# A change to a kernel

A Trainium2 kernel in raw Bass. Each change is traced through the code before it is run; then its result is given, and at the end why.

## The inputs

From the reference program:

~~~python
kernel_name = 'mk_recurrent_d1_jaxref_r8_c8ed87'
_drawn_inputs = setup_inputs
def setup_inputs(seed: int=0):
    np.random.seed(seed)
    _w = jnp.asarray
    def _L0_attn_setup():
        import jax, jax.numpy as jnp
        import numpy as np
        EMBED = 512
        H = 32
        KV = 8
        D = EMBED // H
        REP = H // KV
        def _rope(t, cos, sin):
            t = t.reshape(*t.shape[:-1], 2, D // 2)
            t1, t2 = (t[..., 0, :], t[..., 1, :])
            return jnp.concatenate([t1 * cos - t2 * sin, t1 * sin + t2 * cos], axis=-1)
        key = jax.random.key(seed)
        ks = jax.random.split(key, 7)
        B, S = (1, 256)
        x = jax.random.normal(ks[0], (B, S, EMBED), dtype=jnp.float32)
        wq = jax.random.normal(ks[1], (EMBED, EMBED), dtype=jnp.float32) * 0.02
        bq = jax.random.normal(ks[2], (EMBED,), dtype=jnp.float32) * 0.02
        wk = jax.random.normal(ks[3], (EMBED, KV * D), dtype=jnp.float32) * 0.02
        bk = jax.random.normal(ks[4], (KV * D,), dtype=jnp.float32) * 0.02
        wv = jax.random.normal(ks[5], (EMBED, KV * D), dtype=jnp.float32) * 0.02
        bv = jax.random.normal(ks[6], (KV * D,), dtype=jnp.float32) * 0.02
        return {'x': x, 'wq': wq, 'bq': bq, 'wk': wk, 'bk': bk, 'wv': wv, 'bv': bv}
    _L0_attn_in = _L0_attn_setup()
    def _L0_ffn_setup():
        import jax, jax.numpy as jnp
        import numpy as np
        C_CLAMP = 0.5
        EPS = 1e-06
        key = jax.random.key(seed)
        ks = jax.random.split(key, 6)
        B_, S, D, O, R, E = (4, 256, 512, 512, 16, 8)
        x = jax.random.normal(ks[0], (B_, S, D), dtype=jnp.float32)
        W = jax.random.normal(ks[1], (O, D), dtype=jnp.float32) * (1.0 / np.sqrt(D))
        b = jax.random.normal(ks[2], (O,), dtype=jnp.float32) * 0.01
        A = jax.random.normal(ks[3], (E, D, R), dtype=jnp.float32) * (1.0 / np.sqrt(D))
        Bm = jax.random.normal(ks[4], (E, R, O), dtype=jnp.float32) * (1.0 / np.sqrt(R))
        p_scores = jax.random.uniform(ks[5], (E,), dtype=jnp.float32)
        return {'x': x, 'W': W, 'b': b, 'A': A, 'B': Bm, 'p_scores': p_scores}
    _L0_ffn_in = _L0_ffn_setup()
    _d = {'L0_attn_x': _L0_attn_in['x'], 'L0_attn_wq': _L0_attn_in['wq'], 'L0_attn_bq': _L0_attn_in['bq'], 'L0_attn_wk': _L0_attn_in['wk'], 'L0_attn_bk': _L0_attn_in['bk'], 'L0_attn_wv': _L0_attn_in['wv'], 'L0_attn_bv': _L0_attn_in['bv'], 'L0_ffn_W': _L0_ffn_in['W'], 'L0_ffn_b': _L0_ffn_in['b'], 'L0_ffn_A': _L0_ffn_in['A'], 'L0_ffn_B': _L0_ffn_in['B'], 'L0_ffn_p_scores': _L0_ffn_in['p_scores']}
    _x0 = _d['L0_attn_x']
    _d['L0_attn_x'] = jax.random.normal(jax.random.fold_in(jax.random.key(seed), 1), (1, 1024, 512), dtype=_x0.dtype)
    del _x0
    return _d
def setup_inputs(seed=0):
    import zlib
    import numpy as np
    out = dict(_drawn_inputs(seed))
    spreads = {}
    factors = {'L0_attn_wq': 8.0,
     'L0_attn_bq': 8.0,
     'L0_attn_wk': 8.0,
     'L0_attn_bk': 8.0,
     'L0_attn_wv': 4.183,
     'L0_ffn_W': 2.852,
     'L0_ffn_b': 25.559,
     'L0_ffn_A': 5.79,
     'L0_ffn_B': 5.755,
     'L0_ffn_p_scores': 8.0,
     'L0_attn_bv': 4.493}
    for name, (base, spread) in spreads.items():
        noise = np.random.default_rng([zlib.crc32(name.encode()), seed]).standard_normal(out[name].shape)
        drawn = base * np.exp(spread * noise) if base else spread * noise
        out[name] = jnp.asarray(drawn.astype(out[name].dtype))
    for name, factor in factors.items():
        out[name] = (out[name] * factor).astype(out[name].dtype)
    return out
~~~

## The kernel

This version passes the check below. Parts that the changes do not touch are left out, as marked.

~~~python
from contextlib import ExitStack
import numpy as np
import concourse.bass as bass
from concourse import mybir
from concourse.alu_op_type import AluOpType as ALU
F32 = mybir.dt.float32
BF16 = mybir.dt.bfloat16
F32R = mybir.dt.float32r
ACT = mybir.ActivationFunctionType
AX = mybir.AxisListType
P = 128
S = 1024
E = 512
H, KV = 32, 8
D = E // H
REP = H // KV
NT = S // P
NE = E // P
HALF = S // 2
TH = NT // 2
CHUNKS = H // KV
RANK = 128
PARTS, PART_BUFS, FIRST = 2, 3, 3
Q_SLOTS = (0, 0, 1)
K_SLOTS = (0, 1, 0)
ROWS = 64
KR = D * len(Q_SLOTS)
KM = KR + 2
SLOT_DMAS = 2 * len(Q_SLOTS)
VC = 32
PB = 4
ROW_ORDER = [j // 2 + (D // 2) * (j % 2) for j in range(D)]
PARTNER = [i ^ 4 for i in range(32)]
C_CLAMP, EPS_LN, EPS_M = 0.5, 1e-5, 1e-6
PJ = ([("xT", t, "act") for t in range(4)]
      + [("k", 0, "dve"), ("xT", 4, "act"), ("xT", 5, "act"), ("q", (0, 0), "dve"), ("xT", 6, "act"), ("xT", 7, "act"),
         ("k", 1, "dve"), ("q", (0, 1), "dve")]
# ... lines 38 to 46 stand in the diff
        PJ += [("m", _i, "act")] + ([("m", _i + 1, "act")] if _i == 2 else [])
    PJ += [(_kind, _i, "act" if (_kind, _i) == ("u", 1) else "dve")]
    if (_kind, _i) == ("z", 0):
        PJ += [("max0", 0, "act")]
PJ_AT = {(kind, i): n for n, (kind, i, _) in enumerate(PJ)}
def emptied(n):
    who = PJ[n][2]
    return who, sum(w == who for _, _, w in PJ[:n + 1])
ST_PER, SM_PER = 66, 66
MAX1_AT, MAX0_AT = 9, 41
OUT1_AT, OUT0_AT = 18, 50
LOWEST = -3.0e38
BURST, LAG = 3, 2
BURSTS = -(-REP * NT // BURST)
BLOCKS = 2 + 3 * (NT - 2) // 2
CUTS = ((0, 0, 384), (0, 384, HALF), (1, 0, 256), (1, 256, HALF))
assert BLOCKS == BURSTS
def st_score(g, s, h):
    i = 4 * s + h
    return ST_PER * g + i + (i >= MAX1_AT) + (i >= MAX0_AT)
def st_max1(g):
    return ST_PER * g + MAX1_AT
def st_max0(g):
    return ST_PER * g + MAX0_AT + 1
def block_parts(b):
    if b in (0, BLOCKS - 1):
        return [(0 if b == 0 else NT - 1, 0, HALF)]
    two, third = (b - 1) // 3, (b - 1) % 3
    return [(1 + 2 * two + kt, a, z) for kt, a, z in ((CUTS[0],), CUTS[1:3], CUTS[3:])[third]]
def blocks_through(g, s):
    kt = s % NT
    return 2 * BLOCKS * g + BLOCKS * (s // NT) + (1 + (3 * kt + 1) // 2 if kt < NT - 1 else BLOCKS)
def sm_base(g):
    return 64 + SM_PER * g
def sm_score(g, j):
    return sm_base(g) + j + (1 if j >= OUT1_AT else 0) + (1 if j >= OUT0_AT else 0)
def sm_out1(g):
    return sm_base(g) + OUT1_AT
def sm_out0(g):
    return sm_base(g) + OUT0_AT + 1
LAST = KV - 1
PAIRED = (0, 2, 1, 3)
LAST_RING, LAST_MAX1 = 4, 8
BANK_C, BANK_Z, BANK_M = 2, (3, 0), 1
LAST_BANK_M = (4, "out1", 5, 6, "out0", 7, "tail")
SPLITS = {4: ((0, 1), (2,)), 5: ((3, 4), ()), 6: ((5, 6), (7, 8, 9))}
PIECE_U, PIECE_B = 2 * NE, 2 * NE + 1
PART_PAIRS = ((0, 0), (0, 1), (1, 0))
LATE_UNITS = {0: [(4, 0), (4, 1), (4, 2)], 1: [(4, 3), (4, NE), (5, 0)], 2: [(5, 1), (5, 2), (5, 3)],
              3: [(5, NE), (6, 0), (6, 1)], 4: [(6, 2), (6, 3), (6, NE)], 5: [(7, 0), (7, 1), (7, 2)],
              6: [(7, 3), (7, NE)]}
def last_score(s, k):
    i = 4 * s + k
    return i + (i >= LAST_MAX1)
def last_values(s):
    return 2 * BLOCKS * LAST + (s // 2 + 1 if s < 2 * NT - 2 else s - NT + 2)
def build(nc, x, wq, wk, wv, biases, bv, wT, b, A, B, p_sc, cosT, sinT, ident, identb, ones, out):
    ctx = ExitStack()
    with ctx:
        def sb(name, shape, dt=F32):
            return ctx.enter_context(nc.sbuf_tensor(name, shape, dt))
        def sem(name):
            return ctx.enter_context(nc.semaphore(name))
        with nc.sbuf_tensor("x_high_parts", [P, 2 * NE * HALF], F32R) as x_high_parts:
            pass
        x_sb = sb("x_sb", [P, NT, E])
        n_parts = PART_BUFS * PARTS * HALF
        wq_at = 2 * S + 4 * HALF
        with nc.sbuf_tensor("in_front_of_wq", [P, wq_at], F32):
            with nc.sbuf_tensor("wq_high", [P, NE, E], F32R) as wq_high:
                pass
        arena = sb("arena", [P, n_parts + 2 * HALF * 2 + NE * E + 2 * S])
        probs = arena[:, 0:PB * REP * HALF].rearrange("p (b h n) -> p b h n", b=PB, h=REP)
        def piece(start, *shape):
            letters = "abcd"[:len(shape)]
            return arena[:, start:start + int(np.prod(shape))].rearrange(
                f"p ({' '.join(letters)}) -> p {' '.join(letters)}", **dict(zip(letters, shape)))
# ... lines 124 to 270 left out
        halves = [(kind, i) for kind, i, _ in PJ if kind in "kq"]
# ... lines 272 to 294 left out
        def _(sp):
# ... lines 296 to 318 left out
            def low_rows():
                for n in (0, *range(2, len(halves))):
# ... lines 321 to 332 left out
            first_rows(halves.index(("q", (0, 0))), 0)
            for n, (kind, i) in enumerate(halves):
# ... lines 335 to 338 left out
                if n == len(halves) - 2:
# ... lines 340 to 400 left out
        def _(pool):
# ... lines 402 to 438 left out
                pool.wait_ge(sin_mul, n + 1)
                pool.tensor_tensor(rotated_at(n), rotated_at(n), swp[:, n % 2, :], ALU.add).then_inc(rotated, 1)
            def low_part(n):
                pool.wait_ge(part1, n + 1)
                pool.tensor_tensor(part(n, 1), rotated_at(n), part(n, 0).bitcast(F32),
                                   ALU.subtract).then_inc(part2, 1)
            def low_of_tokens(hh):
                pool.wait_ge(x_high_done, hh + 1)
                for c in range(NE):
                    pool.tensor_tensor(x_low[:, hh, c, :], xT[:, hh, c, :], x_high[:, hh, c, :].bitcast(F32),
                                       ALU.subtract).then_inc((x_low0_done, x_low1_done)[hh], 1)
            def maxima(half, count, filled, emptied_by):
                if count <= 2:
                    pool.wait_ge(sm_free, filled)
                else:
                    pool.wait_ge(max_both, filled)
                if emptied_by is not None:
                    pool.wait_ge(*emptied_by)
                pool.tensor_tensor(maxp[:, half, 0:16], row_top[:, half, :], consts[:, 3:4].broadcast_to((P, 16)),
                                   ALU.add).then_inc(max_hi, 1)
                pool.wait_ge(max_hi, count)
                pool.tensor_tensor(maxp[:, half, 16:32], row_top[:, half, :], maxp[:, half, 0:16],
                                   ALU.subtract).then_inc(max_parts, 1)
            rope_sum(0)
            for n in range(len(halves) - 2):
                low_part(n)
                if (halves[n]) == ("k", 1):
                    pool.tensor_tensor(difference, rotated_at(0), rotated_at(n), ALU.subtract).then_inc(diff_done, 1)
                if halves[n] == ("q", (0, 1)):
                    pool.wait_ge(pj_full, PJ_AT["rows of d", 0] + 1)
                    pool.wait_ge(wq_put, 2 * CHUNKS)
                    low_columns(2)
                    low_columns(3)
                    pool.wait_ge(a_high_done, 1)
                    pool.tensor_tensor(a_low[:, :, :], A_sb[:, :, :], a_high.bitcast(F32),
                                       ALU.subtract).then_inc(a_low_done, 1)
                    pool.wait_ge(pj_full, PJ_AT["q", (1, 0)] + 1)
                    low_of_tokens(0)
                if halves[n] == ("q", (1, 0)):
                    pool.wait_ge(pj_full, PJ_AT["q", (1, 1)] + 1)
                    low_of_tokens(1)
                if halves[n] == ("q", (1, 1)):
                    for k, c in enumerate((0, 1)):
                        pool.wait_ge(wT_high_done, 3 + k)
                        pool.tensor_tensor(by_columns(wT_low_parts[:, c, :]), by_columns(wT_sb[:, c, :]),
                                           wT_high(c).bitcast(F32), ALU.subtract).then_inc(wT_low_pool, 1)
                    pool.wait_ge(b_high_done, 1)
                    pool.tensor_tensor(b_low[:, :], B_sb[:, :], b_high[:, :].bitcast(F32),
                                       ALU.subtract).then_inc(b_low_done, 1)
                if halves[n] == ("q", (2, 0)):
                    maxima(0, 1, 32, None)
                if n < len(halves) - 3:
                    rope_sum(n + 1)
                if (halves[n]) == ("k", 1):
                    pool.wait_ge(diff_hi, 1)
                    pool.tensor_tensor(difference_part(1), difference, difference_part(0).bitcast(F32),
                                       ALU.subtract).then_inc(diff_lo, 1)
            def split(n):
                rope_sum(n)
                low_part(n)
            def gamma(t):
                pool.wait_ge(norm_done, 2 * t + (3 if t == 2 else 2))
                pool.tensor_tensor(gam[:, t, :], norms[:, t, :], consts[:, 1:2].broadcast_to((P, 2)),
                                   ALU.pow).then_inc(pow_step, 1)
                pool.wait_ge(pow_step, 4 * t + 1)
                pool.tensor_scalar(gam[:, t, 1:2], gam[:, t, 1:2], EPS_M, None, ALU.add).then_inc(pow_step, 1)
                pool.wait_ge(pow_step, 4 * t + 2)
                pool.tensor_tensor(gam[:, t, 1:2], gam[:, t, 1:2], consts[:, 2:3], ALU.pow).then_inc(pow_step, 1)
                pool.wait_ge(pow_step, 4 * t + 3)
                pool.tensor_tensor(gam[:, t, 0:1], gam[:, t, 0:1], gam[:, t, 1:2], ALU.mult).then_inc(pow_step, 1)
                pool.wait_ge(pow_step, 4 * t + 4)
                pool.tensor_scalar(gam[:, t, 0:1], gam[:, t, 0:1], C_CLAMP, 1.0, ALU.mult,
                                   ALU.min).then_inc(gamma_done, 1)
            def group_values(g):
                cols = slice(g * D, (g + 1) * D)
                if g >= 2:
                    pool.wait_ge(pv_done, 2 * BLOCKS * (g - 1))
                pool.tensor_tensor(vg[:, g % 2, :, 0:D], v_sb[:, :, cols],
                                   bv_sb[:, cols].unsqueeze(1).broadcast_to((P, NT, D)), ALU.add).then_inc(v_ready, 1)
            gamma(0)
            split(len(halves) - 2)
            gamma(1)
            split(len(halves) - 1)
            pool.wait_ge(pj_dve, emptied(PJ_AT["v", 1])[1])
            pool.wait_ge(bv_in, 16)
            group_values(0)
            maxima(1, 2, 64, None)
            def first_sum(t):
                pool.wait_ge(gamma_done, t + 1)
                pool.wait_ge(pj_act, emptied(PJ_AT["m", t])[1])
                pool.tensor_scalar(m_sb[:, t % 3, :], m_sb[:, t % 3, :], gam[:, t, 0:1], None,
                                   ALU.mult).then_inc(m_scaled, 1)
                pool.wait_ge(m_scaled, {2: 1, 3: 3}[t])
                pool.tensor_tensor(z_sb[:, t, :], z_sb[:, t, :], m_sb[:, t % 3, :], ALU.add).then_inc(gate_in, 1)
            def first_gate(t):
                pool.wait_ge(gate_tanh, t + 1)
                pool.tensor_scalar(m_sb[:, t % 3, :], m_sb[:, t % 3, :], 1.0, None, ALU.add).then_inc(m_scaled, 1)
                pool.wait_ge(m_scaled, {1: 2, 2: 4, 3: 5}[t])
                pool.tensor_tensor(z_sb[:, t, :], z_sb[:, t, :], m_sb[:, t % 3, :], ALU.mult).then_inc(gate_done, 1)
            gamma(2)
            first_sum(2)
            first_gate(1)
            gamma(3)
            first_sum(3)
            first_gate(2)
            def scale_turned(n, to):
                came = turned.rearrange("p (t h c) -> p t h c", t=TH, h=REP)
                sums = rsum[:, :].rearrange("p (t h) -> p t h", t=TH)
                pool.wait_ge(turned_out, n + 1)
                pool.tensor_tensor(sums, came[:, :, :, D], consts[:, 2:3].unsqueeze(2).broadcast_to((P, TH, REP)),
                                   ALU.pow).then_inc(sums_inv, 1)
                pool.wait_ge(sums_inv, n + 1)
                pool.tensor_tensor(to.rearrange("p t (h d) -> p t h d", h=REP), came[:, :, :, 0:D],
                                   sums.unsqueeze(3).broadcast_to((P, TH, REP, D)), ALU.mult).then_inc(heads_scaled, 1)
            def finish(g, half, n, gate_at):
                pool.wait_ge(heads_scaled, 2 * g + half + 1)
                cols = bass.ds(g * (REP * D), REP * D)
                ts = slice(half * TH, (half + 1) * TH)
                pool.tensor_tensor(gated[:, :, :], scaled[:, :, :], gate_at[:, :, cols],
                                   ALU.mult).then_inc(heads_gated, 1)
                pool.wait_ge(heads_gated, n + 1)
                pool.tensor_tensor(x_sb[:, ts, cols], x_sb[:, ts, cols], gated[:, :, :],
                                   ALU.add).then_inc(group_done, 1)
            def split_late(n):
                if n < NE:
                    pool.tensor_copy(late_part(n, 0), x_high[:, 1, n, :]).then_inc(late_high, 1)
                    pool.tensor_copy(late_part(n, 1), x_low[:, 1, n, :]).then_inc(late_low, 1)
                    return
                if n == NE:
                    pool.wait_ge(ffn_in, 80)
                pool.tensor_copy(late_part(n, 0), late_piece(n)).then_inc(late_high, 1)
                pool.wait_ge(late_high, n + 1)
                pool.tensor_tensor(late_part(n, 1), late_piece(n), late_part(n, 0).bitcast(F32),
                                   ALU.subtract).then_inc(late_low, 1)
            def step(g, first=False):
                early, later = SPLITS.get(g, ((), ()))
                if not first:
                    group_values(g)
                    if early:
                        pool.wait_ge(pv_done, 2 * BLOCKS * g)
                    for n in early:
                        split_late(n)
                    scale_turned(2 * g - 1, late_heads[:, :, (g - 1) * (REP * D):g * (REP * D)])
                maxima(0, 2 * g + 3, 2 * g + 1,
                       (pj_full, PJ_AT["max0", 0] + 1) if first else (st_full, st_max0(g - 1) + 1))
                if first:
                    first_gate(3)
                for n in later:
                    split_late(n)
                scale_turned(2 * g, scaled[:, :, :])
                if first:
                    pool.wait_ge(gate_done, TH)
                    for t in range(TH):
                        pool.wait_ge(x_in[t], 32)
                finish(g, 0, g, z_sb)
                maxima(1, 2 * g + 4, 2 * g + 2, (st_full, st_max1(g) + 1))
            step(0, first=True)
            for g in range(1, LAST):
                step(g)
            def add_late(t):
                pool.wait_ge(gate_done, t + 1)
                pool.wait_ge(x_in[t], 32)
                held = late_heads[:, t - TH, 0:LATE]
                pool.tensor_tensor(held, held, late_gate[:, t - TH, 0:LATE], ALU.mult).then_inc(late_scaled, 1)
# ... lines 603 to 615 left out
        def _(act):
# ... lines 617 to 625 left out
                    hh = t // (NT - 1)
                    act.wait_ge(pj_act, (hh + 1) * TH)
                    act.wait_ge(xn_done, (hh + 1) * TH)
                    act.activation(x_high[:, hh], xT[:, hh], ACT.Copy).then_inc(x_high_done, 1)
            def cast(n):
                act.wait_ge(rotated, n + 1)
                if n == FIRST + PART_BUFS:
                    act.wait_ge(first_put[1], 48)
                if n >= FIRST + PART_BUFS:
                    act.wait_ge(stacked[n - PART_BUFS], 16 * SLOT_DMAS)
                act.activation(part(n, 0), rotated_at(n), ACT.Copy).then_inc(part1, 1)
            def put_k(what, i):
                e = PJ_AT[what, i]
                act.wait_ge(pj_full, e + 1)
                rows = slice(i * ROWS, i * ROWS + KR)
                act.activation(k_first[rows, :], pj(e)[rows, :], ACT.Copy).then_inc(pj_act, 1)
            def put_q():
                for h in range(REP):
                    e = PJ_AT["rows of q", h]
                    act.wait_ge(pj_full, e + 1)
                    act.activation(qA[0:ROWS + KR, 0, 0, h, :], pj(e)[0:ROWS + KR, :], ACT.Copy).then_inc(pj_act, 1)
            def keep_u(hh):
                e = PJ_AT["u", hh]
                act.wait_ge(a_in, 32)
                act.wait_ge(pj_full, e + 1)
                act.activation(u_high_part[:, :] if hh == 0 else uT[:, HALF:S], pj(e), ACT.Copy,
                               scale=p_sb[:, 0:1]).then_inc(u_high_done if hh == 0 else pj_act, 1)
            def first_relu(e):
                act.wait_ge(sm_full, 2 * e + 1)
                if e >= 2:
                    act.wait_ge(sm_free, 2 * (e - 1))
                act.activation(relus[:, e % 2, :], sm[:, 2 * e % 4, :], ACT.Relu).then_inc(relu_done, 1)
            def gate_tanh_of(t):
                act.wait_ge(gate_in, t + 1)
                act.activation(m_sb[:, t % 3, :], dense(t), ACT.Tanh, scale=0.5).then_inc(gate_tanh, 1)
            def square_of_m(t, norms_in):
                n = PJ_AT["m", t]
                act.wait_ge(pj_full, n + 1)
                if t == 2:
                    act.wait_ge(pj_full, PJ_AT["m", TH - 1] + 1)
                if t >= 3:
                    act.wait_ge(gate_done, t - 2)
                if t >= 1:
                    act.wait_ge(norm_done, norms_in)
                act.activation(junk[:, 1, :], pj(n), ACT.Square,
                               accum_out=norms[:, t, 1:2]).then_inc(norm_done, 1)
                act.activation(m_sb[:, t % 3, :], pj(n), ACT.Copy).then_inc(pj_act, 1)
            def square_of_z(t):
                if t == TH - 1:
                    act.wait_ge(dense3_free, 1)
                    act.wait_ge(norm_done, 2 * t + 1)
                else:
                    act.wait_ge(pj_dve, emptied(PJ_AT["z", t])[1])
                act.activation(junk[:, 0, :], z_sb[:, t, :], ACT.Square,
                               accum_out=norms[:, t, 0:1]).then_inc(norm_done, 1)
            def squares(t):
                square_of_m(t, 2 * t)
                square_of_z(t)
            for n in range(3):
                cast(n)
            put_q()
            act.wait_ge(diff_done, 1)
            act.activation(difference_part(0), difference, ACT.Copy).then_inc(diff_hi, 1)
            cast(3)
            put_k("rows of k", 1)
            put_k("rows of d", 0)
            def high_of_wT(c):
                act.wait_ge(ffn_in, 48)
                act.wait_ge(wq_low_done, 4)
                act.wait_ge(pj_full, PJ_AT["q", (1, 1)] + 1)
                act.activation(wT_high(c), by_columns(wT_sb[:, c, :]), ACT.Copy).then_inc(wT_high_done, 1)
            entry, waiting = 0, None
            for kind, i, rows in MIXED:
                if kind == "v":
                    cast(waiting)
                    waiting = None
                if (kind, i) == ("z", 2):
# ... lines 703 to 709 stand in the diff
                        high_of_wT(WT_HIGH[kind, i, r])
                    if (kind, i, r) == B_HIGH:
                        act.activation(b_high[:, :], B_sb[:, :], ACT.Copy).then_inc(b_high_done, 1)
                    first_relu(entry)
                    entry += 1
                    if (kind, i, r) == ("q", (1, 0), 1):
# ... lines 716 to 726 stand in the diff
                    keep_u(i)
                if kind == "z" and i != 2:
                    squares(i)
                if (kind, i) == ("z", 0):
                    act.wait_ge(pj_full, PJ_AT["max0", 0] + 1)
                    act.activation(maxT[:, 0, :], pj(PJ_AT["max0", 0]).bitcast(BF16)[0:32, 0:P],
                                   ACT.Copy).then_inc(pj_act, 1)
            def evacuate(blocks, half, free):
                act.wait_ge(pv_done, blocks)
                if free is not None:
                    act.wait_ge(*free)
                act.activation(heads[half], oT[:, :], ACT.Copy).then_inc(heads_out, 1)
            def copy_turned(n, at):
                act.wait_ge(sm_full, at + 1)
                act.wait_ge(heads_scaled, n)
                act.activation(turned, sm[:, at % 4, :], ACT.Copy).then_inc(turned_out, 1)
            def step(g, first=False):
                for s in range(16):
                    for h in range(REP):
                        if 4 * s + h == OUT1_AT and not first:
                            copy_turned(2 * g - 1, sm_out1(g))
                        if 4 * s + h == OUT0_AT:
                            copy_turned(2 * g, sm_out0(g))
                        if 4 * s + h == MAX1_AT:
                            act.wait_ge(st_full, st_max1(g) + 1)
                            if not first:
                                act.wait_ge(max_in, 16 * 2 * g)
                            act.activation(maxT[:, 1, :], st[:, st_max1(0) % 3, :].bitcast(BF16)[0:32, 0:P],
                                           ACT.Copy).then_inc(st_free, 1)
                        if 4 * s + h == MAX0_AT:
                            act.wait_ge(st_full, st_max0(g) + 1)
                            act.wait_ge(max_in, 16 * (2 * g + 1))
                            act.activation(maxT[:, 0, :], st[:, st_max0(0) % 3, :].bitcast(BF16)[0:32, 0:P],
                                           ACT.Copy).then_inc(st_free, 1)
                        act.wait_ge(st_full, st_score(g, s, h) + 1)
                        if h == 0 and not (first and s < PB):
                            act.wait_ge(pv_done, blocks_through(g, s - PB) if s >= PB
                                        else blocks_through(g - 1, s - PB + 16))
                        if first and h == 0 and s == 0:
                            act.wait_ge(sin_mul, len(halves))
                        if first and h == 0 and s == 1:
                            act.wait_ge(part2, len(halves))
                        if first and h == 0 and s == 2:
                            act.wait_ge(dense3_full, 1)
                        if first and h == 0 and s == 3:
                            act.wait_ge(stacked[len(halves) - 1], 16 * SLOT_DMAS)
                        act.activation(probs[:, s % PB, h, :], st[:, st_score(0, s, h) % 3, :], ACT.Exp,
                                       scale=float(D) ** -0.5).then_inc(st_free, 1)
                        if first and (s, h) == (0, 2):
                            square_of_z(2)
                        if first and (s, h) == (2, 1):
                            square_of_z(3)
                        if first and (s, h) in ((1, 1), (5, 3), (8, 3)):
                            gate_tanh_of({1: 1, 5: 2, 8: 3}[s])
                        if (s, h) == (1, 1) and not first:
                            evacuate(blocks_through(g - 1, 2 * NT - 1), 1, (sm_full, sm_out1(g - 1) + 1))
                        if (s, h) == (9, 1):
                            evacuate(blocks_through(g, NT - 1), 0, None if first else (sm_full, sm_out0(g - 1) + 1))
            step(0, first=True)
            for g in range(1, LAST):
                step(g)
            for s in range(2 * NT):
                if 4 * s == LAST_MAX1:
                    act.wait_ge(last_full, LAST_MAX1 + 1)
                    act.wait_ge(max_in, 16 * 2 * LAST)
                    act.activation(maxT[:, 1, :], last_bank(LAST_MAX1).bitcast(BF16)[0:32, 0:P],
                                   ACT.Copy).then_inc(last_free, 1)
                act.wait_ge(pv_done, last_values(s - PB) if s >= PB else blocks_through(LAST - 1, s - PB + 2 * NT))
                for k, h in enumerate(PAIRED):
                    act.wait_ge(last_full, last_score(s, k) + 1)
                    act.activation(probs[:, s % PB, h, :], last_bank(last_score(s, k)), ACT.Exp,
                                   scale=float(D) ** -0.5).then_inc(last_free, 1)
                if s == 1:
                    evacuate(2 * BLOCKS * LAST, 1, (sm_full, sm_out1(LAST - 1) + 1))
                if s == NT + 1:
                    evacuate(last_values(NT - 1), 0, (sm_full, sm_out0(LAST - 1) + 1))
                if s in (7, 10, 13):
                    gate_tanh_of({7: 4, 10: 5, 13: 6}[s])
            gate_tanh_of(7)
            evacuate(last_values(2 * NT - 1), 1, (m_full, LAST_BANK_M.index("out1") + 1))
        @block.vector
        def _(dve):
            def normalise(t):
                dve.wait_ge(rstd_done, t + 1)
                if t >= 2:
                    dve.wait_ge(pj_full, PJ_AT["xT", t - 2] + 1)
                dve.tensor_scalar(xn[:, t % 2, :], x_sb[:, t, :], mv[:, t, 0:1], rstd[:, t:t + 1],
                                  ALU.subtract, ALU.mult).then_inc(xn_done, 1)
            dve.memset(zeros, 0.0).then_inc(zeros_set, 1)
            for t in range(NT):
                dve.wait_ge(x_in[t], 16)
                dve.bn_stats(stats[:, t, :], x_sb[:, t, :]).then_inc(stats_done, 1)
                dve.wait_ge(stats_done, t + 1)
                dve.bn_aggr(mv[:, t, :], stats[:, t, :]).then_inc(mean_var, 1)
                if t >= 1:
                    normalise(t - 1)
            normalise(NT - 1)
            def rope(kind, i):
                n = halves.index((kind, i))
                col = CHUNKS if kind == "k" else i[0]
                hh = i if kind == "k" else i[1]
                e = PJ_AT[kind, i]
                tok = slice(hh * HALF, (hh + 1) * HALF)
                dve.wait_ge(pj_full, e + 1)
                if n >= 2:
                    dve.wait_ge(part2, n - 1)
                if n == 4:
                    dve.wait_ge(diff_done, 1)
                dve.scalar_tensor_tensor(rotated_at(n), pj(e), bias[:, col, 0:1], cos_sb[:, tok],
                                         ALU.add, ALU.mult).then_inc(cos_mul, 1)
                dve.stream_shuffle(swp[:, n % 2, :], pj(e), PARTNER).then_inc(pj_dve, 1)
                dve.wait_ge(pj_dve, emptied(e)[1])
                dve.scalar_tensor_tensor(swp[:, n % 2, :], swp[:, n % 2, :], bias[:, col, 1:2], sin_sb[:, tok],
                                         ALU.add, ALU.mult).then_inc(sin_mul, 1)
            dve.wait_ge(small_in, 64)
            dve.wait_ge(tab_in, 64)
            for kind, i in halves[:4]:
                rope(kind, i)
            def keep_values(hh):
                e = PJ_AT["v", hh]
                dve.wait_ge(pj_full, e + 1)
                dve.tensor_copy(v_sb[:, hh * TH:(hh + 1) * TH, :],
                                pj(e).rearrange("p (t n) -> p t n", t=TH)).then_inc(pj_dve, 1)
            keep_values(0)
            def top_of_sum(to, bank, n):
                dve.wait_ge(relu_done, n + 1)
                return dve.tensor_tensor_reduce(relus[:, n % 2, :], bank, relus[:, n % 2, :], 1.0, LOWEST,
                                                ALU.add, ALU.max, to)
            def first_row_max(e):
                dve.wait_ge(sm_full, 2 * e + 2)
                top_of_sum(row_top[:, e // 16, e % 16:e % 16 + 1], sm[:, (2 * e + 1) % 4, :], e).then_inc(sm_free, 2)
            def row_max(g, j, count):
                n, e = sm_score(g, j), j // 2
                dve.wait_ge(sm_full, n + 1)
                dve.tensor_reduce(half_top[:, e // 16, e % 16, j % 2:j % 2 + 1], sm[:, n % 4, :], AX.X,
                                  ALU.max).then_inc(sm_free, count)
            def both_halves(g, half):
                dve.wait_ge(sm_free, sm_score(g, 32 * half + 31) + 1)
                dve.wait_ge(max_parts, 2 * g + half + 1)
                dve.tensor_tensor(row_top[:, half, :], half_top[:, half, :, 0], half_top[:, half, :, 1],
                                  ALU.max).then_inc(max_both, 1)
            def gate_sum(t):
                dve.wait_ge(gamma_done, t + 1)
                if t < TH:
                    dve.wait_ge(pj_act, emptied(PJ_AT["m", t])[1])
                dve.scalar_tensor_tensor(dense(t), m_sb[:, t % 3, :], gam[:, t, 0:1], dense(t),
                                         ALU.mult, ALU.add).then_inc(gate_in, 1)
            def gate(t):
# ... lines 875 to 881 stand in the diff
                                  wT_high(c).bitcast(F32), ALU.subtract).then_inc(wT_low_dve, 1)
            def low_of_u():
                dve.wait_ge(u_high_done, 1)
                dve.scalar_tensor_tensor(u_low, pj(PJ_AT["u", 0]), p_sb[:, 0:1], u_high_part[:, :].bitcast(F32),
                                         ALU.mult, ALU.subtract).then_inc(pj_dve, 1)
            def add_b(t):
                e = PJ_AT["z", t]
                dve.wait_ge(pj_full, e + 1)
                dve.tensor_tensor(z_sb[:, t, :], pj(e), b_sb[:, :], ALU.add).then_inc(pj_dve, 1)
            n = 0
            for kind, i, rows in MIXED:
# ... lines 893 to 900 stand in the diff
                        low_of_wT(WT_LOW[kind, i, r] - 2, WT_LOW[kind, i, r])
                    if (kind, i, r) in gate_work:
                        stage, t = gate_work[kind, i, r]
                        stage(t)
                if kind == "q":
                    rope("q", i)
                if (kind, i) == ("u", 0):
# ... lines 908 to 915 stand in the diff
                dve.wait_ge(m_full, use + 1)
                dve.wait_ge(heads_scaled, n)
                if done is not None:
                    dve.wait_ge(group_done, done)
                dve.reciprocal(rsum[:, :].rearrange("p (t h) -> p t h", t=TH), bank[:, :, :, D]).then_inc(sums_inv, 1)
                dve.wait_ge(sums_inv, n + 1)
                dve.tensor_tensor(to.rearrange("p t (h d) -> p t h d", h=REP), bank[:, :, :, 0:D],
                                  rsum[:, :].rearrange("p (t h) -> p t h", t=TH).unsqueeze(3)
                                  .broadcast_to((P, TH, REP, D)), ALU.mult).then_inc(heads_scaled, 1)
                dve.wait_ge(heads_scaled, n + 1)
                dve.sem_inc(m_free, 1)
            def group(g, first=False):
                for j in range(64):
                    if j == 1 and not first:
                        both_halves(g - 1, 1)
                    if j == 33:
                        both_halves(g, 0)
                    row_max(g, j, 2 if j in (OUT1_AT - 1, OUT0_AT - 1) else 1)
                    if first and j == 5:
                        dve.wait_ge(dense3_full, 1)
                        dve.tensor_tensor(z_sb[:, TH - 1, :], oT[:, :], b_sb[:, :], ALU.add).then_inc(dense3_free, 1)
            group(0, first=True)
            for g in range(1, LAST):
                group(g)
            both_halves(LAST - 1, 1)
            def late_dense(t):
                unread = uT[:, 0:HALF]
                use = LAST_BANK_M.index(t)
                dve.wait_ge(z_full, t - TH + 1)
                dve.tensor_tensor(dense(t), sm[:, BANK_Z[t % 2], :], b_sb[:, :], ALU.add).then_inc(z_free, 1)
                dve.wait_ge(gate_done, t - 2)
                dve.wait_ge(m_full, use + 1)
                dve.tensor_copy(m_sb[:, t % 3, :], sm[:, BANK_M, :]).then_inc(m_free, 1)
                dve.wait_ge(z_free, t - TH + 1)
                dve.wait_ge(m_free, use + 1)
                for k, values in ((1, m_sb[:, t % 3, :]), (0, dense(t))):
                    dve.wait_ge(norm_done, 2 * t + 1 - k)
                    dve.scalar_tensor_tensor(unread, values, 1.0, values, ALU.mult, ALU.mult,
                                             accum_out=norms[:, t, k:k + 1]).then_inc(norm_done, 1)
            late_dense(4)
            scale_heads("out1", 2 * LAST - 1, late_heads[:, :, LATE - REP * D:LATE], None)
            gate_sum(4)
            late_dense(5)
            gate(4)
            gate_sum(5)
            late_dense(6)
            gate(5)
            gate_sum(6)
            scale_heads("out0", 2 * LAST, scaled[:, :, :], LAST)
            late_dense(7)
            gate(6)
            gate_sum(7)
            gate(7)
            scale_heads("tail", 2 * LAST + 1, scaled[:, :, :], LAST + 1)
            dve.tensor_tensor(scaled[:, :, :], scaled[:, :, :], late_gate[:, :, LATE:E], ALU.mult).then_inc(last_gated, 1)
            dve.wait_ge(last_gated, 1)
            for t in range(TH, NT):
                dve.wait_ge(x_in[t], 32)
            dve.tensor_tensor(x_sb[:, TH:NT, LATE:E], x_sb[:, TH:NT, LATE:E], scaled[:, :, :],
                              ALU.add).then_inc(group_done, 1)
        @block.tensor
        def _(pe):
            def claim(n):
                if n >= 4:
                    who, count = emptied(n - 4)
                    pe.wait_ge(pj_act if who == "act" else pj_dve, count)
            def project(kind, i, weight, columns, moving, rows=0):
                n = PJ_AT[kind, i]
                claim(n)
                for c in range(NE):
                    mm = pe.matmul(pj(n), weight[:, c, columns], moving[:, c, :], start=(c == 0), stop=(c == NE - 1))
                    if c == NE - 1:
                        mm.then_inc(pj_full, 1)
                    if c % 2 == 1:
                        for _ in range(max(0, min(2, rows - (c - 1)))):
                            next_maximum()
            def project_parts(kind, i, stationary, moving, rows):
                n = PJ_AT[kind, i]
# ... lines 994 to 1042 left out
            def put_rows(kind, i):
# ... lines 1044 to 1047 left out
                for which in range(PARTS):
# ... lines 1049 to 1051 left out
                    else:
                        of = halves.index(("k", i) if kind == "rows of k" else ("q", (0, 0)))
# ... lines 1054 to 1069 left out
            for kind, i, _ in PJ[:PJ_AT["q", (1, 0)]]:
# ... lines 1071 to 1077 left out
                elif kind == "k":
# ... lines 1079 to 1081 left out
                elif kind == "q":
                    pe.wait_ge(wq_put, 2)
                    project("q", i, wq_sb, slice(0, P), xT[:, i[1]])
                elif kind == "v":
# ... lines 1086 to 1099 left out
            def next_maximum():
# ... lines 1101 to 1107 left out
                elif e == 16:
# ... lines 1109 to 1169 left out
            for n in (0, *range(2, len(halves) - 2)):
# ... lines 1171 to 1193 left out
            def group(g, first=False):
                rows = slice(ROWS * (g % 2), ROWS * (g % 2) + KM)
                for i in range(64):
# ... lines 1197 to 1224 left out
                    elif half == 1:
                        values(g, 0, burst - LAG + BLOCKS)
                    elif first:
# ... lines 1228 to 1247 left out
            def claim_last(n):
                if n >= LAST_RING:
                    pe.wait_ge(last_free, n - LAST_RING + 1)
                elif n == 3:
# ... lines 1252 to 1274 left out
            def late_unit(t, c):
                if c < NE:
                    if c == 0 and t < TH + 2:
                        pe.wait_ge(sm_free, sm_score(LAST - 1, 62) + 1)
                    elif c == 0:
# ... lines 1280 to 1293 left out
            def last_group():
                pe.wait_ge(low_in, 48)
                pe.wait_ge(late_low, 2 * NE + 2)
                for u in range(NT):
# ... lines 1298 to 1313 left out
                    elif u < NT - 1:
# ... lines 1315 to 1321 left out
            for n in range(len(halves) - 2, len(halves)):
# ... lines 1323 to 1370 left out
~~~

## The check

Each version is built for the chip and then run in the instruction-level simulator with its race detector on. The run must end, and the outputs must be finite and agree with the reference within bounds. A version can fail by a data race, a semaphore race, a deadlock, NaN or inf, wrong values, a read of memory that it has not written, or a refusal by the build. The simulator fills memory that was never written with NaN and refuses most reads of bytes that still belong to an earlier tile.

## Change 1, to the kernel above

~~~diff
--- before.py
+++ after.py
@@ -38,9 +38,10 @@
       + [("rows of q", h, "act") for h in range(REP)]
       + [("v", 0, "dve"), ("rows of k", 1, "act"), ("rows of d", 0, "act")])
 MIXED = [("q", (1, 0), 4), ("v", 1, 0), ("q", (1, 1), 4), ("u", 0, 3), ("q", (2, 0), 3), ("u", 1, 3), ("q", (2, 1), 3),
-         ("z", 0, 3), ("q", (3, 0), 2), ("z", 1, 2), ("q", (3, 1), 2), ("z", 2, 3)]
+         ("z", 0, 3), ("q", (3, 0), 2), ("q", (3, 1), 2), ("z", 1, 2), ("z", 2, 3)]
 WT_HIGH = {("u", 0, 0): 2, ("u", 0, 1): 3, ("q", (2, 0), 0): 0, ("q", (2, 0), 1): 1}
 B_HIGH = ("u", 0, 2)
+CAST_LATER = (("u", 0), ("z", 2))
 WT_LOW = {("u", 0, 2): 2, ("u", 1, 1): 3}
 for _kind, _i, _rows in MIXED:
     if _kind == "z":
@@ -703,7 +704,7 @@
                     square_of_m(2, 4)
                     square_of_m(3, 5)
                 for r in range(rows):
-                    if r == 2 and waiting is not None:
+                    if r == 2 and waiting is not None and (kind, i) not in CAST_LATER:
                         cast(waiting)
                         waiting = None
                     if (kind, i, r) in WT_HIGH:
@@ -716,11 +717,11 @@
                         act.wait_ge(a_in, 32)
                         act.wait_ge(pj_full, PJ_AT["xT", NT - 1] + 1)
                         act.activation(a_high, A_sb[:, :, :], ACT.Copy).then_inc(a_high_done, 1)
-                    if (kind, i, r) == ("z", 1, 1):
+                    if (kind, i, r) == ("q", (3, 1), 1):
                         gate_tanh_of(0)
                 if kind == "q":
                     waiting = halves.index((kind, i))
-                elif waiting is not None:
+                elif waiting is not None and (kind, i) != CAST_LATER[0]:
                     cast(waiting)
                     waiting = None
                 if kind == "u":
@@ -875,7 +876,7 @@
                 dve.wait_ge(gate_tanh, t + 1)
                 dve.scalar_tensor_tensor(dense(t), m_sb[:, t % 3, :], 1.0, dense(t),
                                          ALU.add, ALU.mult).then_inc(gate_done, 1)
-            gate_work = {("z", 1, 0): (gate_sum, 0), ("q", (3, 1), 0): (gate, 0), ("z", 2, 0): (gate_sum, 1)}
+            gate_work = {("q", (3, 1), 0): (gate_sum, 0), ("z", 1, 0): (gate, 0)}
             def low_of_wT(k, c):
                 dve.wait_ge(wT_high_done, k + 1)
                 dve.tensor_tensor(by_columns(wT_low_parts[:, c, :]), by_columns(wT_sb[:, c, :]),
@@ -893,8 +894,6 @@
                 if (kind, i) == ("z", 0):
                     dve.wait_ge(ffn_in, 48)
                 for r in range(rows):
-                    if (kind, i, r) == ("z", 2, 2):
-                        add_b(2)
                     first_row_max(n)
                     n += 1
                     if (kind, i, r) in WT_LOW:
@@ -908,8 +907,9 @@
                     low_of_u()
                 if kind == "v":
                     keep_values(i)
-                if kind == "z" and i != 2:
+                if kind == "z":
                     add_b(i)
+            gate_sum(1)
             def scale_heads(what, n, to, done):
                 use = LAST_BANK_M.index(what)
                 bank = sm[:, BANK_M, :].rearrange("p (t h c) -> p t h c", t=TH, h=REP)
~~~

### Trace

1. The diff, hunk by hunk.
- Hunk 1: `MIXED` swaps `("q",(3,1),2)` and `("z",1,2)`, so `PJ`, `PJ_AT`, `emptied` and the banks `pj(n)` change. New name `CAST_LATER`.
- Hunk 2 (ACT): the `r == 2` cast is skipped for `("u",0)` and `("z",2)`. Touches `part1`, `part(n,0)`.
- Hunk 3 (ACT): `gate_tanh_of(0)` moves to `("q",(3,1),1)`. The end-of-entry cast is skipped for `("u",0)`.
- Hunk 4 (DVE): `gate_sum(0)` goes to `("q",(3,1),0)`, `gate(0)` to `("z",1,0)`, and `gate_sum(1)` leaves the table.
- Hunk 5 (DVE): the early `add_b(2)` is removed.
- Hunk 6 (DVE): `add_b(i)` runs for every z, and `gate_sum(1)` follows the loop.

2. Halves: 0 k0, 1 q(0,0), 2 k1, 3 q(0,1), 4 q(1,0), 5 q(1,1), 6 q(2,0), 7 q(2,1), 8 q(3,0), 9 q(3,1). The swap leaves this list unchanged.

3. ACT casts before the change: cast 4 at v1, cast 5 at `("u",0,2)`, cast 6 at `("u",1,2)`, cast 7 at `("z",0,2)`, cast 8 at the end of z1, cast 9 at `("z",2,2)`.

4. ACT casts after the change, run by hand.
- q(1,0): `waiting` = 4. v1: `cast(4)`.
- q(1,1): rows 0 to 3 see `waiting` None, then `waiting` = 5.
- u0: at r == 2 the entry is in `CAST_LATER`, so no cast. At the end `(kind, i) != CAST_LATER[0]` is false, so no cast. `waiting` stays 5.
- q(2,0), 3 rows: at r == 2 `cast(5)`, then `waiting` = 6.
- u1, r == 2: `cast(6)`. q(2,1): `waiting` = 7. z0, r == 2: `cast(7)`.
- q(3,0), 2 rows: r never reaches 2, then `waiting` = 8.
- q(3,1), 2 rows: `for r in range(rows)` gives r = 0, 1, so no cast. Then `if kind == "q": waiting = halves.index((kind, i))` overwrites 8 with 9.
- z1, 2 rows: at the end `elif waiting is not None` gives `cast(9)`, and `waiting` = None.
- z2: nothing waiting.

Is `cast(8)` issued anywhere else? The printed calls are `cast(0..2)`, `cast(3)`, and those through `waiting`. The lines of the loop that stand in the diff show only the two sites above. The line `if (kind, i) == ("z", 2):` is followed by `square_of_m(2, 4)` and `square_of_m(3, 5)`. If the file line numbering hides a line there, it runs after `waiting` is None. So `cast(8)` is never issued. `part1` is incremented 9 times in place of 10: casts 0 to 7 and 9.

5. The waits of `cast(9)`. It holds `act.wait_ge(rotated, n + 1)`, which is `rotated` >= 10. It also holds `stacked[6]`.
- Pool increments `rotated` in `rope_sum`. `rope_sum(0)` comes first, then `rope_sum(n+1)` for n < 7, giving 8 in total.
- Pool then runs `gamma(0)` and `split(8)`. That is `rope_sum(8)`, giving `rotated` = 9, and `low_part(8)` with `pool.wait_ge(part1, n + 1)`, which is `part1` >= 9.
- At that point `part1` = 8, from casts 0 to 7. The only increment left is `cast(9)`.
- `cast(9)` needs `rotated` = 10, which comes from `rope_sum(9)` in `split(9)`. That call stands behind `low_part(8)` in Pool's queue. The Trainium skill, "PSUM — Partial Sum Buffer", states that the ScalarE, VectorE and GpSimdE queues are strict FIFO.
- The cycle: Pool waits for `part1` >= 9 from ACT, and ACT waits for `rotated` >= 10 from Pool. This holds on every schedule that gets this far.
- Even without the cycle, `low_part(9)` would wait for `part1` >= 10, which is never reached.

6. Does the delay of `cast(5)` stop the run earlier?
- `cast(5)` now stands after `keep_u(0)`, `high_of_wT(0)`, `high_of_wT(1)` and `first_relu` of entries 11 and 12 (q(1,0) rows 0–3, q(1,1) rows 4–7, u0 rows 8–10, q(2,0) rows 11–13).
- Those relus need PE's `next_maximum` and DVE's `sm_free`.
- DVE's `rope` of n waits `part2 >= n-1`. `rope(q(2,0))` has n = 6 and needs `part2` >= 5, from `low_part(4)` and cast 4, which is met. `rope(q(2,1))` has n = 7 and needs `low_part(5)`, but this rope comes after rows 17–19, later than `cast(5)`.
- Pool after `low_part(5)` waits `wT_high_done` 3 and 4 and `b_high_done`. All of these are now issued on ACT before `cast(5)`.
- PE's projection of q(2,0) needs `claim` of an entry four back, plus waits in lines left out. The PE lines for the MIXED part are not printed.
- In the printed lines no cycle closes here. Any cycle in the hidden lines would also be a hang.

7. `cast(5)` reading `rotated_at(5)` later: who overwrites it? DVE's `rope` n = 7 waits `part2` >= 6, which follows `low_part(5)`, which follows `part1` >= 6. That wait closes the overwrite. The target `part(5,0)` is written later than before, and its readers are gated by counters. `part1` counts stay in order through 8, since ACT issues casts 0 to 7 in sequence.

8. Gate work for tile 0.
- `gate_sum(0)` at `("q",(3,1),0)` waits `gamma_done` >= 1 and `pj_act` for m0. Pool's `gamma(0)` precedes `split(8)` and needs `norm_done` >= 2 from `squares(0)` at the end of z0, which is reachable.
- `dense(0)` was written by `add_b(0)`, ordered through `square_of_z(0)`'s `pj_dve` wait and then gamma.
- `gate_tanh_of(0)` waits `gate_in` >= 1, and ACT reaches it at `("q",(3,1),1)` before `cast(9)`.
- `gate(0)` waits `gate_tanh` >= 1. Each access has its wait.
- `rope(q(3,1))` has n = 9 and waits `part2` >= 8, from `low_part(7)`, which is met. Its write of `swp[:, 1]` follows `rope_sum(7)` by the same chain.

9. `PJ` order after the swap: m0, z0, max0, q(3,0), q(3,1), m1, z1, m2, m3, z2.
- `claim` of m1 needs max0 emptied by ACT, done at the end of z0.
- `claim` of z1 needs q(3,0) emptied. m2 needs q(3,1). m3 needs m1 emptied by `squares(1)`, which stands behind `cast(9)` on ACT, so PE stalls there.
- DVE's order of `pj_dve` increments (rope q30, rope q31, `add_b(1)`, `add_b(2)`) matches `PJ`. `emptied` therefore names the right events.

10. Late DVE work. `add_b(2)` and `gate_sum(1)` need z2 and `gamma_done` >= 2. `gamma(1)` stands behind the stuck `low_part(8)`, so `gamma_done` >= 2 is never reached. No new operand, shape or allocation appears, and the build has nothing new to refuse.

11. Weighing. The lost `cast(8)` gives a certain cycle between Pool's `wait_ge(part1, 9)` and ACT's `wait_ge(rotated, 10)`. Because `low_part(8)` never passes its wait, no unwritten `part(8,0)` is read by it. The moved accesses before the stall are each closed by a wait (steps 7 and 8). The forecast is a deadlock.

Verdict before the run: it deadlocks (chance of passing: 2 in 100).

### Result

The version deadlocked.

~~~text
DeadlockException: Deadlock detected!
simulate(): machine quiescent with 48 timeline(s) still parked — deadlock:
  core 0 I-158: parked on SemWait { wait: SyncWait { sync_type: semaphore, id: 132, ant_name: Some("part1"), wait_mode: sem_ge_imm, wait_value: Some(9), wait_reg: None }, receive_overhead_ns: 0 }
  core 0 I-2471: parked on SemWait { wait: SyncWait { sync_type: semaphore, id: 173, ant_name: Some("sm_full"), wait_mode: sem_ge_imm, wait_value: Some(60), wait_reg: None }, receive_overhead_ns: 11 }
  core 0 I-3974: parked on SemWait { wait: SyncWait { sync_type: semaphore, id: 126, ant_name: Some("pj_act"), wait_mode: sem_ge_imm, wait_value: Some(18), wait_reg: None }, receive_overhead_ns: 29 }
~~~

## Trying a fix

Steps 4 and 5 found it: I-158 waits for `part1` >= 9, as `low_part(8)` does. A repair must issue `cast(8)` before q(3,1) replaces `waiting`, and hold `cast(9)` past `squares(1)`, because `gamma(1)` precedes `split(9)`. Hunk 6 also frees `first_sum(2)` from `gate_sum(1)`.

~~~diff
--- before.py
+++ after.py
@@ -531,4 +531,5 @@
                                    ALU.mult).then_inc(m_scaled, 1)
                 pool.wait_ge(m_scaled, {2: 1, 3: 3}[t])
+                pool.wait_ge(gate_in, t)
                 pool.tensor_tensor(z_sb[:, t, :], z_sb[:, t, :], m_sb[:, t % 3, :], ALU.add).then_inc(gate_in, 1)
             def first_gate(t):
@@ -721,6 +722,8 @@
                         gate_tanh_of(0)
                 if kind == "q":
+                    if waiting is not None:
+                        cast(waiting)
                     waiting = halves.index((kind, i))
-                elif waiting is not None and (kind, i) != CAST_LATER[0]:
+                elif waiting is not None and (kind, i) not in (CAST_LATER[0], ("z", 1)):
                     cast(waiting)
                     waiting = None
~~~

`cast(8)` needs only `rope_sum(8)` and `stacked[5]`. `cast(9)` moves to the end of z2, after `squares(1)` has supplied `gamma(1)` with `norm_done` >= 4. The new `gate_in` wait puts `gate_sum(1)` before Pool's increment, so `gate_tanh_of(1)` counts the right two. `gate_sum(1)` needs only work ahead of `first_sum(2)`, so no printed cycle opens. The risk is in left-out PE and SP lines that may depend on the new order. Chance of passing: 80 in 100.

The patched version passed the check.

The run confirms that both casts are issued and that `cast(9)` can wait until the end of z2; the patched version was not run on a chip. The lost cast is cured. Both halves of "must" are too strong: a list in place of `waiting` could issue `cast(8)` later, and running `split(9)` ahead of `gamma(1)` would also open the second cycle in the printed lines. The list was not run. Without the `gate_in` wait, no printed line orders `first_sum(2)` after `gate_sum(1)` or after the wait in `gate_tanh_of(1)`. Only left-out lines could make the `gate_in` wait surplus, and it was not tested alone.

## Why change 1 failed

The rule comes from the code: `low_part(n)` needs n + 1 casts, and `waiting` holds one half, so each half must be cast before the next q entry writes over it. Before the change z1 stood between q(3,0) and q(3,1), and its `elif waiting is not None` branch cast half 8.

A chip would hang too (not run): the Trainium skill, "Debugging Trainium Hangs", lists unsatisfiable semaphore waits as a cause.

The trace in hindsight. Steps 4 and 5 decided it.

Step 9 is off by one, since `claim(n)` looks four entries back. "`claim` of m1 needs max0" is false: it needs z0. "z1 needs q(3,0)": max0. "m2 needs q(3,1)": q(3,0). "m3 needs m1 … PE stalls there": m3 needs q(3,1), and z2 needs m1, so PE stalls at z2.

The result settles step 6's doubt: no earlier cycle stopped the run. Steps 7 and 8 rested on the left-out definitions of `rotated_at`, `part` and `dense`. The trace missed the second cycle: `gamma(1)` waits for `squares(1)`, which stands behind `cast(9)`, which needs `split(9)`. Step 10 did not ask what orders the `gate_in` increments of `gate_sum(1)` and `first_sum(2)`; the patched version orders them.

To carry over. When a change reorders a schedule list whose loop carries one deferred item such as `waiting`, run the loop by hand and check that each item is issued before the variable is overwritten. Then recount each semaphore against its waits and follow every moved producer around the engine queues for further cycles.
